# A change to a kernel

A Trainium2 kernel in Tile for eight cores. Each change is traced through the code before it is run; then its result is given, and at the end why.

## The inputs

From the reference program:

~~~python
kernel_name = 'mk_cond_resid_d2_seqx_r2_fb6e60'
~~~

The reference program's inputs, by name, type and shape, before any split over the cores:

~~~text
x: bfloat16 [8, 512, 512]
cond_1024: bfloat16 [8, 512]
L0_cond_Wx: bfloat16 [512, 2048]
L0_cond_Wh: bfloat16 [512, 2048]
L0_cond_b: bfloat16 [2048]
L1_cond_conv_b: bfloat16 [512]
L1_cond_Wp: bfloat16 [512, 128]
L1_cond_bp: bfloat16 [128]
L1_cond_Ws: bfloat16 [512, 64]
L1_cond_bs: bfloat16 [64]
L1_cond_A_log: bfloat16 [64]
L1_cond_dt_log: bfloat16 [64]
L1_cond_Wo: bfloat16 [64, 512]
L1_cond_bo: bfloat16 [512]
~~~

## The kernel

This version passes the check below.

~~~python
import ml_dtypes
import numpy as np
import concourse.bass as bass
from concourse import mybir
from concourse.libnrt import (
    PhysicalAddress,
    get_dma_mask_from_physical,
    logical_to_physical_core_id,
)
BF = mybir.dt.bfloat16
F16 = mybir.dt.float16
F32 = mybir.dt.float32
AF = mybir.ActivationFunctionType
ALU = mybir.AluOpType
ET = mybir.EngineType
P = 128
B, T, D, H = 8, 512, 512, 512
L = 11
NC = -(-T // L)
TP = NC * L
K = 8
KT = D // P
J0 = 4
ROUNDS = 3
S0 = 2
SW = NC + S0 + 1
NW = NC + 1
QW = [sum(1 for c in range(NC) if c * L + j < T) for j in range(L)]
QO = [sum(QW[:j]) for j in range(L)]
CQ = [0, 12, 24, 35, 47]
SEGS = [(0, 6, 47), (6, 11, 46)]
PE_A = ("x1 x0 x3 x2 X1 X0 k21 k22 k20 k00 k02 k12 k32 k30 k11 k10 k13 k31 k01 k33 k03 k23 "
        "O21 O31 O11 O01 O20 O10 O00 O30")
ACT_A = "s2 t2 s0 t0 s1 t1 t3 s3 o1 c2 o0 c0 c1 c3"
DVE_A = "p2 p0 s2 p1 s0 p3 s1 s3 h2 h0 h1 h3"
PE_F = ("x3 x2 x1 k20 k21 k22 O21 k02 k00 k10 k12 k30 k33 k32 O31 O11 k01 O01 k23 k31 k11 k13 O10 O30 O00 k03 O20 "
        "c0 c2 c1 c3")
ACT_F = "t2 s2 s0 t0 t1 s1 t3 s3 c2 o1 o0 c0 c1 c3"
DVE_F = "b0 a1 p2 s2 p0 a0 p1 s0 p3 s1 h2 s3 h0 h1 h3"
ORDER_A, ORDER_F = (PE_A, ACT_A, DVE_A), (PE_F, ACT_F, DVE_F)
H_F = [int(o[1]) for o in DVE_F.split() if o[0] == "h"]
NPAIR = [2, 1, 1, 1, 1, 1, 1]
TOL = 2.0 ** -7
def input_shard_spec():
    return {"x": (("core_a", "core_b", "hbm"), None, None)}
def kernel(tc, ins, outs):
    nc = tc.nc
    out = outs[0]
    x = ins["x"]
    pid = nc.gpsimd.partition_id()
    with tc.sbuf_pool(name="w", bufs=1) as wp, tc.sbuf_pool(name="s", bufs=2) as sp, \
            tc.psum_pool(name="ps", bufs=1) as pp:
        def sb(shape, dt, name):
            return wp.tile(shape, dt, name=name)
        def ps(shape, dt, tag):
            return pp.tile(shape, dt, name=tag)
        ident = sb([P, P], BF, "ident")
        ident_d = nc.inline_tensor(np.eye(P).astype(ml_dtypes.bfloat16), name="ident_tab")
        nc.sync.dma_start(out=ident[:], in_=ident_d[:])
        warm = sb([P, 512], BF, "warm")
        nc.vector.memset(warm[:], 0.0)
        xn = sb([P, 4, D], BF, "xn")
        xr = x[0].rearrange("(i p) d -> p i d", p=P)
        for i in range(0, 4, 2):
            nc.sync.dma_start(out=xn[:, i:i + 2], in_=xr[:, i:i + 2])
        Wx = sb([P, KT, 4 * H], BF, "Wx")
        Wh = sb([P, KT, 4 * H], BF, "Wh")
        wxr = ins["L0_cond_Wx"].rearrange("(k p) n -> p k n", p=P)
        whr = ins["L0_cond_Wh"].rearrange("(k p) n -> p k n", p=P)
        rows = sb([16, P], BF, "rows")
        rows5 = sb([5, P], BF, "rows5")
        rows64 = sb([2, 64], BF, "rows64")
        bsr = sb([1, 64], BF, "bsr")
        condr = sb([8, D], BF, "condr")
        for lo, hi in ((0, 1), (1, 2), (2, 4)):
            nc.sync.dma_start(out=Wx[:, :, lo * H:hi * H], in_=wxr[:, :, lo * H:hi * H])
        nc.scalar.dma_start(out=rows[:], in_=ins["L0_cond_b"].rearrange("(r p) -> r p", p=P))
        nc.scalar.dma_start(out=rows64[0:1, :], in_=ins["L1_cond_A_log"].rearrange("(r p) -> r p", p=64))
        nc.scalar.dma_start(out=rows64[1:2, :], in_=ins["L1_cond_dt_log"].rearrange("(r p) -> r p", p=64))
        nc.sync.dma_start(out=condr[:], in_=ins["cond_1024"][:, :])
        nc.sync.dma_start(out=rows5[0:4, :], in_=ins["L1_cond_conv_b"].rearrange("(r p) -> r p", p=P))
        nc.sync.dma_start(out=rows5[4:5, :], in_=ins["L1_cond_bp"].rearrange("(r p) -> r p", p=P))
        nc.sync.dma_start(out=bsr[:], in_=ins["L1_cond_bs"].rearrange("(r p) -> r p", p=64))
        for lo, hi in ((0, 2), (2, 4)):
            nc.sync.dma_start(out=Wh[:, lo:hi, :], in_=whr[:, lo:hi, :])
        Wp = sb([P, KT, P], BF, "Wp")
        nc.sync.dma_start(out=Wp[:], in_=ins["L1_cond_Wp"].rearrange("(k p) n -> p k n", p=P))
        Ws = sb([P, KT, P], BF, "Ws")
        nc.gpsimd.memset(Ws[:], 0.0)
        nc.sync.dma_start(out=Ws[:, :, 0:64], in_=ins["L1_cond_Ws"].rearrange("(k p) n -> p k n", p=P))
        Wo = sb([65, D], BF, "Wo")
        nc.sync.dma_start(out=Wo[0:64, :], in_=ins["L1_cond_Wo"][:, :])
        nc.sync.dma_start(out=Wo[64:65, :], in_=ins["L1_cond_bo"].rearrange("(r p) -> r p", r=1))
        def spin(n, tag):
            pw = ps([P, 512], F32, tag)
            for _ in range(n):
                nc.tensor.matmul(pw[:], lhsT=warm[:, 0:P], rhs=warm[:], start=True, stop=True)
        Hs = [[sb([P, SW], F16, f"h{g}_{p}") for p in range(2)] for g in range(KT)]
        GC = [sb([P, 2, SW], F16, f"gc{g}") for g in range(KT)]
        x1 = [sb([P, L, NW], BF, f"x1_{g}") for g in range(KT)]
        x1t = [sb([P, NC, L], BF, f"x1t_{g}") for g in range(KT)]
        for g in range(KT):
            nc.gpsimd.memset(GC[g][:], 0.0)
        xT = sb([P, KT, NC, L], BF, "xT")
        xTf = xT[:].rearrange("p k c j -> p k (c j)")
        nc.gpsimd.memset(xTf[:, :, T:TP], 0.0)
        scr = sb([P, 2], F32, "scr")
        cols = sb([P, 16], F32, "cols")
        bpc = sb([P, 1], F32, "bpc")
        c64 = sb([64, 3], F32, "c64")
        cbT = sb([P, KT], BF, "cbT")
        condT = sb([P, KT, 8], F32, "condT")
        sps = sb([64, 2], F32, "sps")
        def transpose_x():
            nc.scalar.activation(scr[:, 0:1], warm[:, 0:1], AF.Softplus)
            spin(7, "g3")
            for i in range(4):
                px = ps([P, KT, P], BF, f"g{i}")
                for k in range(KT):
                    nc.tensor.transpose(px[:, k, :], xn[:, i, k * P:(k + 1) * P], ident[:])
                if i % 2:
                    nc.scalar.copy(xTf[:, :, i * P:(i + 1) * P], px[:])
                else:
                    nc.vector.tensor_copy(xTf[:, :, i * P:(i + 1) * P], px[:])
            spin(4, "u")
        def small_a():
            p6 = ps([64, 4], BF, "g1")
            nc.tensor.transpose(p6[:, 0:2], rows64[:], ident[0:2, 0:2])
            nc.vector.tensor_copy(c64[:, 0:2], p6[:, 0:2])
            nc.scalar.activation(sps[:], c64[:, 0:2], AF.Softplus)
            nc.scalar.activation(scr[0:64, 0:1], sps[:, 0:1], AF.Sigmoid)
            pt = ps([P, 16], BF, "g0")
            nc.tensor.transpose(pt[:], rows[:], ident[0:16, 0:16])
            nc.vector.tensor_copy(cols[:], pt[:])
        def small_b():
            pc = ps([P, KT, 8], BF, "g2")
            for k in range(KT):
                nc.tensor.transpose(pc[:, k, :], condr[:, k * P:(k + 1) * P], ident[0:8, 0:8])
            nc.vector.tensor_copy(condT[:], pc[:])
            for g in range(KT):
                for p in range(2):
                    nc.gpsimd.tensor_copy(Hs[g][p][:, 1:2], condT[:, g, bass.ds(pid, 1)])
            p5 = ps([P, 6], BF, "g3")
            nc.tensor.transpose(p5[:, 0:5], rows5[:], ident[0:5, 0:5])
            nc.vector.tensor_copy(cbT[:], p5[:, 0:4])
            nc.vector.tensor_copy(bpc[:], p5[:, 4:5])
            pbs = ps([64, 2], BF, "g1")
            nc.tensor.transpose(pbs[:, 0:1], bsr[:], ident[0:1, 0:1])
            nc.vector.tensor_copy(c64[:, 2:3], pbs[:, 0:1])
        dec1 = sb([64, 1], F32, "dec1")
        decay = sb([64, P], F32, "decay")
        def params():
            nc.gpsimd.tensor_mul(dec1[:], sps[:, 0:1], sps[:, 1:2])
            nc.gpsimd.tensor_scalar(dec1[:], dec1[:], -1.0, 1.0, ALU.mult, ALU.add)
            nc.gpsimd.memset(decay[:], 1.0)
            nc.gpsimd.tensor_scalar_mul(decay[:], decay[:], dec1[:])
        xw = sb([P, L, 4 * KT, NC], BF, "xw")
        XB = ["proj", "u", "o0", "o1"]
        def slot(g, gate):
            return 12 + g if gate == 2 else 3 * g + min(gate, 2)
        def xproj(po, m, j0, j1, start):
            g, gate = m % 4, m // 4
            for k in range(KT):
                nc.tensor.matmul(po, lhsT=Wx[:, k, gate * H + g * P:gate * H + (g + 1) * P],
                                 rhs=xT[:, k, :, j0:j1], start=start and k == 0, stop=(k == KT - 1),
                                 skip_group_check=True)
        def xevac(po, m, j0, j1):
            g, gate = m % 4, m // 4
            bias = cols[:, gate * 4 + g:gate * 4 + g + 1]
            dst = xw[:, j0:j1, slot(g, gate), :]
            src = po.rearrange("p c j -> p j c")
            if m % 2:
                nc.vector.tensor_scalar_add(dst, src, bias)
            else:
                nc.scalar.activation(dst, src, AF.Identity, bias=bias)
        manual = tc.manual_schedule(engines={ET.PE, ET.Activation, ET.DVE})
        manual.__enter__()
        transpose_x()
        small_a()
        for m in range(16):
            px = ps([P, NC, L - J0], F32, XB[m % 4])
            xproj(px[:], m, J0, L, True)
            xevac(px[:], m, J0, L)
            if m == 11:
                small_b()
                params()
        manual.__exit__(None, None, None)
        Wc = sb([P, KT, K, P], BF, "Wc")
        def fold(k, tap):
            nc.gpsimd.tensor_scalar_mul(Wc[:, k, tap, :], Wp[:, k, :], condT[:, k, tap:tap + 1])
        steps = [(0, j) for j in range(J0, L)] + [(r, j) for r in range(1, ROUNDS) for j in range(L)]
        pproj = pu = None
        def conv(j, k):
            for tap in range(K):
                jo = j + K - 1 - tap
                sh = jo // L
                jo %= L
                w = QW[jo]
                nc.tensor.matmul(pproj[:, QO[jo] + sh:QO[jo] + w], lhsT=Wc[:, k, tap, :],
                                 rhs=x1[k][:, j, 0:w - sh],
                                 start=conv.first and tap == 0, stop=(j == L - 1 and conv.n == KT - 1 and tap == K - 1),
                                 skip_group_check=True)
            nc.tensor.matmul(pu[:, QO[j]:QO[j] + QW[j]], lhsT=Ws[:, k, :], rhs=x1[k][:, j, 0:QW[j]],
                             start=conv.first, stop=(j == L - 1 and conv.n == KT - 1),
                             skip_group_check=True)
            conv.first = False
            conv.n = (conv.n + 1) % KT
        conv.first = True
        conv.n = 0
        pairs = [0, 2, 4, 6, 12, 14, 8, 10]
        ones = sb([P, 1], BF, "ones")
        nc.gpsimd.memset(ones[:], 1.0)
        signs = sb([P, 4, P], BF, "signs")
        for k, f in enumerate((1.0, 0.5, -1.0, -0.5)):
            nc.gpsimd.tensor_scalar_mul(signs[:, k, :], ident[:], f)
        okf = sb([P, 2], BF, "okf")
        mx = sb([P, 2], F32, "mx")
        oki = sb([1, 1], mybir.dt.int32, "oki")
        okn = sb([1, 1], F32, "okn")
        okr = sb([1, 16], F32, "okr")
        nc.gpsimd.memset(okr[:], 0.0)
        ends = sb([P, 2, KT, NC], F16, "ends")
        def end(cur, w, g):
            return (GC[g][:, 1] if w else Hs[g][cur])[:, S0:S0 + NC - 1]
        def residual(pd, cur, w):
            for n, g in enumerate(H_F):
                nc.tensor.matmul(pd[:, g], lhsT=signs[:, 2 + w, :], rhs=ends[:, w, g, 0:NC - 1],
                                 start=n == 0, stop=False, skip_group_check=True)
                nc.tensor.matmul(pd[:, g], lhsT=signs[:, w, :], rhs=end(cur, w, g),
                                 start=False, stop=n == KT - 1, skip_group_check=True)
        def step(cur, j, first, last, npair, order):
            pe, act, dve = order
            off = S0 - 1 if j == 0 else S0
            if first:
                gp = [xw[:, j, 3 * g:3 * g + 3] for g in range(KT)]
                op_ = [xw[:, j, 12 + 2 * o:14 + 2 * o] for o in range(2)]
            else:
                gp = [ps([P, 3, NC], F32, f"g{g}")[:] for g in range(KT)]
                op_ = [ps([P, 2, NC], F32, f"o{o}")[:] for o in range(2)]
            fresh = {("x", g) for g in range(KT)} | {("X", o) for o in range(2)}
            left = {t + str(g): KT for t in "kO" for g in range(KT)}
            for op in pe.split():
                a = int(op[1])
                if op[0] in "xX" and not first:
                    dst = (gp[a] if op[0] == "x" else op_[a]).rearrange("p a c -> p (a c)")
                    lo, n = (3 * a, 3) if op[0] == "x" else (12 + 2 * a, 2)
                    nc.tensor.matmul(dst, lhsT=ident[:], rhs=xw[:, j, lo:lo + n].rearrange("p a c -> p (a c)"),
                                     start=True, stop=False, skip_group_check=True)
                    fresh.discard((op[0], a))
                elif op[0] in "kO" and not first:
                    b = int(op[2])
                    left[op[0] + op[2]] -= 1
                    if op[0] == "k":
                        blocks = [(gp[b][:, i], gate, b) for i, gate in enumerate((0, 1, 3))]
                    else:
                        blocks = [(op_[b][:, i], 2, 2 * b + i) for i in range(2)]
                    for dst, gate, g in blocks:
                        key = ("x" if op[0] == "k" else "X", b)
                        nc.tensor.matmul(dst, lhsT=Wh[:, a, gate * H + g * P:gate * H + (g + 1) * P],
                                         rhs=Hs[a][1 - cur][:, off:off + NC],
                                         start=key in fresh, stop=left[op[0] + op[2]] == 0, skip_group_check=True)
                        fresh.discard(key)
                elif op[0] == "c" and last and j > 0:
                    conv(j - 1, a)
            late = []
            for _ in range(npair):
                m = pairs.pop(0)
                po = ps([P, 2, NC, J0], F32, XB[len(pairs) % 2])
                for i in range(2):
                    xproj(po[:, i], m + i, 0, J0, i == 0)
                late += [(po[:, i], m + i) for i in range(2)]
            gt, og, ab, tcn = {}, {}, {}, {}
            lag = []
            def add(eng, g):
                eng.tensor_add(x1[g][:, j, 0:NC], xT[:, g, :, j], Hs[g][cur][:, S0:S0 + NC])
            act, dve = act.split(), [op for op in dve.split() if not first or op[0] not in "ab"]
            done = set()
            added = {op[1] for op in dve if op[0] == "b"}, {op[1] for op in dve if op[0] == "a"}
            def wait(op):
                if op[0] == "c":
                    return "s" + op[1] not in done
                return op[1] in added[op[0] == "o"] and ("a" if op[0] == "o" else "b") + op[1] not in done
            while act or dve:
                while act and not wait(act[0]):
                    op = act.pop(0)
                    g = int(op[1])
                    if op[0] == "s":
                        gt[g] = sp.tile([P, 2, NW], F16, name=f"gt{g}")
                        nc.scalar.activation(gt[g][:, :, 0:NC], gp[g][:, 0:2], AF.Sigmoid)
                    elif op[0] == "t":
                        nc.scalar.activation(GC[g][:, 0, off:off + NC], gp[g][:, 2], AF.Tanh)
                    elif op[0] == "o":
                        og[g] = sp.tile([P, 2, NW], F16, name=f"og{g}")
                        nc.scalar.activation(og[g][:, :, 0:NC], op_[g], AF.Sigmoid)
                    else:
                        tcn[g] = sp.tile([P, NW], F16, name=f"tc{g}")
                        nc.scalar.activation(tcn[g][:, 0:NC], GC[g][:, 1, S0:S0 + NC], AF.Tanh)
                    done.add("a" + op)
                while dve:
                    op = dve[0]
                    g = int(op[1])
                    if op[0] in "ab":
                        n, lo = (3, 3 * g) if op[0] == "b" else (2, 12 + 2 * g)
                        t = sp.tile([P, n, NW], F32, name=f"pre{op}")
                        src = gp if op[0] == "b" else op_
                        nc.vector.tensor_add(t[:, :, 0:NC], src[g], xw[:, j, lo:lo + n])
                        src[g] = t[:, :, 0:NC]
                        done.add(op)
                        dve.pop(0)
                        continue
                    need = {"p": {"as" + op[1], "at" + op[1]}, "s": set(),
                            "h": {"ac" + op[1], f"ao{g // 2}"}}[op[0]]
                    if not need <= done:
                        break
                    dve.pop(0)
                    if op[0] == "p":
                        ab[g] = sp.tile([P, 2, NW], F16, name=f"ab{g}")
                        nc.vector.tensor_mul(ab[g][:, :, 0:NC], gt[g][:, :, 0:NC], GC[g][:, :, off:off + NC])
                    elif op[0] == "s":
                        nc.vector.tensor_add(GC[g][:, 1, S0:S0 + NC], ab[g][:, 0, 0:NC], ab[g][:, 1, 0:NC])
                        done.add(op)
                    else:
                        nc.vector.tensor_mul(Hs[g][cur][:, S0:S0 + NC], og[g // 2][:, g % 2, 0:NC], tcn[g][:, 0:NC])
                        if last and (j < L - 1 or g == H_F[0]):
                            add(nc.gpsimd, g)
                        elif last:
                            for q in lag:
                                add(nc.vector, q)
                            lag[:] = [g]
            for g in lag:
                add(nc.vector, g)
            for po, m in late:
                xevac(po, m, 0, J0)
            if last:
                for g in H_F:
                    nc.gpsimd.tensor_copy(x1t[g][:, :, j], x1[g][:, j, 0:NC])
        folds = [(k, tap) for k in range(KT) for tap in range(K)]
        mine = [sb([P, D], BF, f"mine{i}") for i in range(4)]
        every = [sb([P, B, D], BF, f"every{i}") for i in range(4)]
        Bt = sb([64, TP], BF, "Bt")
        Ct = sb([64, TP], BF, "Ct")
        v = sb([64, TP], BF, "v")
        st = sb([64, T], F32, "st")
        y = sb([65, T], BF, "y")
        nc.gpsimd.memset(y[64:65], 1.0)
        pbias = sb([P, 1], F32, "pbias")
        def ssm(cur, check):
            def tmaj(t, j0, j1, w):
                return t[:].rearrange("p (c j) -> p j c", j=L)[:, j0:j1, 0:w]
            def qmaj(t, lo, hi, j0, j1, w):
                return t[lo:hi, QO[j0]:QO[j0] + (j1 - j0) * w].rearrange("p (j c) -> p j c", c=w)
            def vout(j0, j1, w):
                nc.vector.scalar_tensor_tensor(tmaj(v, j0, j1, w), qmaj(pu, 0, 64, j0, j1, w), c64[:, 2:3],
                                               tmaj(Bt, j0, j1, w), ALU.add, ALU.mult)
            def spb(j0, j1, w):
                nc.scalar.activation(tmaj(Bt, j0, j1, w), qmaj(pproj, 0, 64, j0, j1, w), AF.Softplus, bias=pbias[0:64])
            def tanhc(i):
                c0, c1 = CQ[i], CQ[i + 1]
                for j0, j1, w in SEGS:
                    hi = min(c1, w)
                    nc.scalar.activation(tmaj(Ct, j0, j1, hi)[:, :, c0:], qmaj(pproj, 64, 128, j0, j1, w)[:, :, c0:hi],
                                         AF.Tanh, bias=pbias[64:128])
            def scan(i):
                s = slice(i * P, (i + 1) * P)
                nc.vector.tensor_tensor_scan(st[:, s], decay[:], v[:, s], 0.0 if i == 0 else st[:, i * P - 1:i * P],
                                             ALU.mult, ALU.add)
            def yout(i):
                s = slice(i * P, (i + 1) * P)
                nc.vector.scalar_tensor_tensor(y[0:64, s], st[:, s], sps[:, 1:2], Ct[:, s], ALU.mult, ALU.mult)
                nc.tensor.matmul(po[i][:], lhsT=y[:, s], rhs=Wo[:], start=False, stop=True, skip_group_check=True)
            def evac(i):
                if i % 2:
                    nc.vector.tensor_copy(mine[i][:], po[i][:])
                else:
                    nc.scalar.copy(mine[i][:], po[i][:])
            nc.scalar.activation(scr[:, 1:2], warm[:, 0:1], AF.Softplus)
            if check:
                pd = [ps([P, KT, NC - 1], F32, f"o{w}") for w in range(2)]
                residual(pd[1], cur, 1)
                nc.vector.tensor_reduce(mx[:, 1:2], pd[1][:], mybir.AxisListType.XY, ALU.max, apply_absolute_value=True)
            for n, k in enumerate(H_F):
                if check and n == KT - 2:
                    residual(pd[0], cur, 0)
                conv(L - 1, k)
            if check:
                nc.vector.tensor_reduce(mx[:, 0:1], pd[0][:], mybir.AxisListType.XY, ALU.max, apply_absolute_value=True)
                nc.vector.tensor_scalar(okf[:], mx[:], TOL, None, ALU.is_le)
            for seg in SEGS:
                spb(*seg)
                vout(*seg)
            po = [ps([P, D], F32, f"g{i}") for i in range(4)]
            for i in range(4):
                for k in H_F:
                    nc.tensor.matmul(po[i][:, k * P:(k + 1) * P],
                                     lhsT=x1t[k][:].rearrange("p c j -> p (c j)")[:, i * P:(i + 1) * P],
                                     rhs=ident[:], start=(k == H_F[0]), stop=False, skip_group_check=True)
                if check and i == 0:
                    pok = ps([1, 2], F32, "o1")
                    nc.tensor.matmul(pok[:], lhsT=ones[:], rhs=okf[:], start=True, stop=True)
                    nc.vector.tensor_copy(okr[:, 0:2], pok[:])
            if check:
                spin(4, "o0")
            scan(0)
            scan(1)
            tanhc(0)
            yout(0)
            scan(2)
            tanhc(1)
            yout(1)
            scan(3)
            evac(0)
            tanhc(2)
            yout(2)
            evac(1)
            tanhc(3)
            yout(3)
            evac(2)
            evac(3)
        with tc.manual_schedule(engines={ET.PE, ET.Activation, ET.DVE}):
            for n, (r, j) in enumerate(steps):
                last = r == ROUNDS - 1
                if last and j == 0:
                    pproj = ps([P, T], F32, "proj")
                    pu = ps([P, T], F32, "u")
                step(n % 2, j, n == 0, last, NPAIR[n] if n < len(NPAIR) else 0,
                     ORDER_F if n and not r or last and j > 0 else ORDER_A)
                if r == ROUNDS - 2 and j == L - 1:
                    for w in (1, 0):
                        for g in range(KT):
                            nc.gpsimd.tensor_copy(ends[:, w, g, 0:NC - 1], end(n % 2, w, g))
                if r == 0 and not pairs or r == 1:
                    for _ in range(4):
                        if folds:
                            fold(*folds.pop(0))
                if r == 1 and j == 0:
                    pb = ps([P, 1], F32, "proj")
                    for k in range(KT):
                        nc.tensor.matmul(pb[:], lhsT=Wp[:, k, :], rhs=cbT[:, k:k + 1],
                                         start=(k == 0), stop=(k == KT - 1))
                    nc.vector.tensor_add(pbias[:], pb[:], bpc[:])
            ssm(n % 2, True)
        flags = sb([1, B, 16], F32, "flags")
        manual = tc.manual_schedule(engines={ET.SP, ET.DVE})
        manual.__enter__()
        with tc.collective(replica_groups=[list(range(8))], shared_outs=[e[:] for e in every] + [flags[:]],
                           sems=5) as cc:
            cc.remote_dma_broadcast_einops(flags[:], okr[:], remote_sem=cc.sems[4], repeat="R p f -> S p R f")
            cc.wait_inc(cc.sems[4], 16, acquire=[flags[:]])
            nc.vector.tensor_reduce(okn[:], flags[:], mybir.AxisListType.XY, ALU.add)
            nc.vector.tensor_copy(oki[:], okn[:])
            for arm in tc.SwitchCoreId([ET.Pool, ET.SP], n=128):
                rank = arm.logical % 8
                base = arm.logical - rank
                phys = [logical_to_physical_core_id(base + r, arm.node_id_4, trn_type="TRN2") for r in range(8)]
                if rank:
                    pa = PhysicalAddress.from_phys(phys[0], node_id=arm.node_id_4)
                    for i in range(4):
                        cc.remote_dma(every[i][:, rank, :], mine[i][:], remote_sem=cc.sems[i],
                                      pid=pa.pnc, routing_id=pa.rid,
                                      dma_engine_mask=get_dma_mask_from_physical(phys[rank], phys[0]))
                else:
                    cc.wait_entry_barrier(synchronizes=[e[:] for e in every])
                    total = sum(bin(get_dma_mask_from_physical(phys[r], phys[0])).count("1") for r in range(1, 8))
                    for i in range(4):
                        nc.sync.dma_start(out=out[0, i * P:(i + 1) * P, :], in_=mine[i][:])
                    for i in range(4):
                        cc.wait_inc(cc.sems[i], total, acquire=[every[i][:]])
                        nc.sync.dma_start(out=out[1:B, i * P:(i + 1) * P, :].rearrange("b p d -> p b d"),
                                          in_=every[i][:, 1:B, :])
        ok = nc.values_load(oki[:], min_val=0, max_val=2 * B * P)
        manual.__exit__(None, None, None)
        with tc.If(ok < 2 * B * P):
            with tc.For_i(0, NC):
                for j in range(L):
                    step((j + 1) % 2, j, False, False, 0, ORDER_A)
                for g in range(KT):
                    nc.vector.tensor_copy(Hs[g][0][:, S0:S0 + NC], Hs[g][1][:, S0:S0 + NC])
            conv.first = True
            for j in range(L):
                step((j + 1) % 2, j, False, True, 0, ORDER_F)
            ssm(1, False)
            with tc.collective(replica_groups=[list(range(8))], shared_outs=[e[:] for e in every], sems=4) as cc:
                for i in range(4):
                    cc.remote_dma_broadcast_einops(every[i][:], mine[i][:], remote_sem=cc.sems[i],
                                                   repeat="R p d -> S p R d")
                for i in range(4):
                    cc.wait_inc(cc.sems[i], 16, acquire=[every[i][:]])
            for i in range(4):
                nc.scalar.dma_start(out=out[:, i * P:(i + 1) * P, :].rearrange("b p d -> p b d"), in_=every[i][:])
~~~

## The check

Each version is built for the chip and then run in the instruction-level simulator with its race detector on. The run must end, and the outputs must be finite and agree with the reference within bounds. A version can fail by a data race, a semaphore race, a deadlock, NaN or inf, wrong values, a read of memory that it has not written, or a refusal by the build. The simulator fills memory that was never written with NaN and refuses most reads of bytes that still belong to an earlier tile. Tile gives a tile its slot at its first write; tiles of one tag take their slots in the order in which the code first writes them, while other ready work may be reordered; a deadlock over slots is found when the kernel is built.

## Change 1, to the kernel above

~~~diff
--- before.py
+++ after.py
@@ -33,8 +33,7 @@
         "O21 O31 O11 O01 O20 O10 O00 O30")
 ACT_A = "s2 t2 s0 t0 s1 t1 t3 s3 o1 c2 o0 c0 c1 c3"
 DVE_A = "p2 p0 s2 p1 s0 p3 s1 s3 h2 h0 h1 h3"
-PE_F = ("x3 x2 x1 k20 k21 k22 O21 k02 k00 k10 k12 k30 k33 k32 O31 O11 k01 O01 k23 k31 k11 k13 O10 O30 O00 k03 O20 "
-        "c0 c2 c1 c3")
+PE_F = ("x3 x2 x1 k20 k21 k22 O21 k02 k00 k10 k12 k30 k33 k32 O31 O11 k01 O01 k23 k31 k11 k13 O10 O30 O00 k03 O20")
 ACT_F = "t2 s2 s0 t0 t1 s1 t3 s3 c2 o1 o0 c0 c1 c3"
 DVE_F = "b0 a1 p2 s2 p0 a0 p1 s0 p3 s1 h2 s3 h0 h1 h3"
 ORDER_A, ORDER_F = (PE_A, ACT_A, DVE_A), (PE_F, ACT_F, DVE_F)
@@ -190,21 +189,29 @@
             nc.gpsimd.tensor_scalar_mul(Wc[:, k, tap, :], Wp[:, k, :], condT[:, k, tap:tap + 1])
         steps = [(0, j) for j in range(J0, L)] + [(r, j) for r in range(1, ROUNDS) for j in range(L)]
         pproj = pu = None
-        def conv(j, k):
-            for tap in range(K):
-                jo = j + K - 1 - tap
-                sh = jo // L
-                jo %= L
+        def conv(j, k, n=1):
+            def mm(po, lhsT, jo, sh, ji, m):
                 w = QW[jo]
-                nc.tensor.matmul(pproj[:, QO[jo] + sh:QO[jo] + w], lhsT=Wc[:, k, tap, :],
-                                 rhs=x1[k][:, j, 0:w - sh],
-                                 start=conv.first and tap == 0, stop=(j == L - 1 and conv.n == KT - 1 and tap == K - 1),
+                nc.tensor.matmul(po[:, QO[jo]:QO[jo] + m * w].rearrange("p (j c) -> p j c", c=w)[:, :, sh:], lhsT=lhsT,
+                                 rhs=x1[k][:, ji:ji + m, 0:w - sh], start=mm.first, stop=mm.last,
                                  skip_group_check=True)
-            nc.tensor.matmul(pu[:, QO[j]:QO[j] + QW[j]], lhsT=Ws[:, k, :], rhs=x1[k][:, j, 0:QW[j]],
-                             start=conv.first, stop=(j == L - 1 and conv.n == KT - 1),
-                             skip_group_check=True)
+                mm.first = False
+            mm.last = False
+            for po, taps in ((pproj, [(K - 1 - tap, Wc[:, k, tap, :]) for tap in range(K)]), (pu, [(0, Ws[:, k, :])])):
+                mm.first = conv.first
+                for a, lhsT in taps:
+                    outs_ = [((j + i + a) % L, (j + i + a) // L, j + i) for i in range(n)]
+                    last = j + n == L and conv.n == KT - 1 and a == 0
+                    if n == 2 and outs_[0][1] == outs_[1][1] and QW[outs_[0][0]] == QW[outs_[1][0]]:
+                        mm.last = last
+                        mm(po, lhsT, *outs_[0], 2)
+                    else:
+                        for o in outs_:
+                            mm.last = last and o is outs_[-1]
+                            mm(po, lhsT, *o, 1)
             conv.first = False
-            conv.n = (conv.n + 1) % KT
+            if j + n == L:
+                conv.n = (conv.n + 1) % KT
         conv.first = True
         conv.n = 0
         pairs = [0, 2, 4, 6, 12, 14, 8, 10]
@@ -239,6 +246,13 @@
                 op_ = [ps([P, 2, NC], F32, f"o{o}")[:] for o in range(2)]
             fresh = {("x", g) for g in range(KT)} | {("X", o) for o in range(2)}
             left = {t + str(g): KT for t in "kO" for g in range(KT)}
+            late = []
+            for _ in range(npair):
+                m = pairs.pop(0)
+                po = ps([P, 2, NC, J0], F32, XB[len(pairs) % 2])
+                late += [(po[:, i], m + i) for i in range(2)]
+            if late:
+                xproj(*late[0], 0, J0, True)
             for op in pe.split():
                 a = int(op[1])
                 if op[0] in "xX" and not first:
@@ -260,15 +274,11 @@
                                          rhs=Hs[a][1 - cur][:, off:off + NC],
                                          start=key in fresh, stop=left[op[0] + op[2]] == 0, skip_group_check=True)
                         fresh.discard(key)
-                elif op[0] == "c" and last and j > 0:
-                    conv(j - 1, a)
-            late = []
-            for _ in range(npair):
-                m = pairs.pop(0)
-                po = ps([P, 2, NC, J0], F32, XB[len(pairs) % 2])
-                for i in range(2):
-                    xproj(po[:, i], m + i, 0, J0, i == 0)
-                late += [(po[:, i], m + i) for i in range(2)]
+            for po, m in late[1:]:
+                xproj(po, m, 0, J0, False)
+            if last and j > 1:
+                for k in H_F if j == L - 1 else H_F[2:] if j % 2 else H_F[:2]:
+                    conv(j - 2 - j % 2, k, 2)
             gt, og, ab, tcn = {}, {}, {}, {}
             lag = []
             def add(eng, g):
@@ -368,6 +378,9 @@
                 s = slice(i * P, (i + 1) * P)
                 nc.vector.scalar_tensor_tensor(y[0:64, s], st[:, s], sps[:, 1:2], Ct[:, s], ALU.mult, ALU.mult)
                 nc.tensor.matmul(po[i][:], lhsT=y[:, s], rhs=Wo[:], start=False, stop=True, skip_group_check=True)
+            def store(i):
+                if check:
+                    nc.scalar.dma_start(out=out[0, i * P:(i + 1) * P, :], in_=mine[i][:])
             def evac(i):
                 if i % 2:
                     nc.vector.tensor_copy(mine[i][:], po[i][:])
@@ -410,12 +423,15 @@
             scan(3)
             evac(0)
             tanhc(2)
+            store(0)
             yout(2)
             evac(1)
             tanhc(3)
             yout(3)
             evac(2)
             evac(3)
+            for i in range(1, 4):
+                store(i)
         with tc.manual_schedule(engines={ET.PE, ET.Activation, ET.DVE}):
             for n, (r, j) in enumerate(steps):
                 last = r == ROUNDS - 1
@@ -423,7 +439,7 @@
                     pproj = ps([P, T], F32, "proj")
                     pu = ps([P, T], F32, "u")
                 step(n % 2, j, n == 0, last, NPAIR[n] if n < len(NPAIR) else 0,
-                     ORDER_F if n and not r or last and j > 0 else ORDER_A)
+                     ORDER_F if r == 0 and n or r == 1 and j == 0 or last and j > 1 else ORDER_A)
                 if r == ROUNDS - 2 and j == L - 1:
                     for w in (1, 0):
                         for g in range(KT):
@@ -462,8 +478,6 @@
                     cc.wait_entry_barrier(synchronizes=[e[:] for e in every])
                     total = sum(bin(get_dma_mask_from_physical(phys[r], phys[0])).count("1") for r in range(1, 8))
                     for i in range(4):
-                        nc.sync.dma_start(out=out[0, i * P:(i + 1) * P, :], in_=mine[i][:])
-                    for i in range(4):
                         cc.wait_inc(cc.sems[i], total, acquire=[every[i][:]])
                         nc.sync.dma_start(out=out[1:B, i * P:(i + 1) * P, :].rearrange("b p d -> p b d"),
                                           in_=every[i][:, 1:B, :])
~~~

### Trace

1. The hunks in order.
 - `PE_F` loses its `c` tokens.
 - `conv` takes `n` and can merge two time slots into one matmul. It touches banks `proj` and `u`, plus `x1`, `Wc` and `Ws`.
 - In `step`, the `late` tiles (tags `u`, `proj`) are made before the PE list. `late[0]` is projected first with start True.
 - After the PE list, `late[1:]` is projected with start False, and `conv(j - 2 - j % 2, k, 2)` is called.
 - `store(i)` sends `mine[i]` to `out[0, ...]` from the scalar queue inside `ssm`.
 - `ORDER_F` / `ORDER_A` are selected for different steps.
 - The `nc.sync` stores of `mine[i]` are removed from the rank 0 arm.

2. Constants. T=512, L=11, NC=47. c=46 gives 506+j<512 only for j<6, so QW is 47 for j=0..5 and 46 for j=6..10. QO is 0, 47, 94, 141, 188, 235, 282, 328, 374, 420, 466, and the last slot ends at 512. `H_F` is [2, 0, 1, 3].

3. Does the new `conv` cover every (slot, k) once? In the last round, j=2 calls conv(0) for k=2,0, and j=3 calls conv(0) for k=1,3. j=4,5 call conv(2), j=6,7 call conv(4), and j=8,9 call conv(6). At j=10, `H_F if j == L - 1` calls conv(8) for all four. `ssm` then runs conv(10) with n=1. Slots 0..10 are each covered once per k.
 The slots read are at most j-1 (j=2 reads slots 0,1; j=10 reads 8,9). Those are written by `add` in steps already traced, so coverage and freshness hold.

4. Is the merged AP right? For j=0, a=7, `outs_` is (7,0,0),(8,0,1), both width 46. The output is `pproj[:, 328:420]` viewed as [P,2,46], and the rhs is `x1[k][:, 0:2, 0:46]`. For j=4, a=0 the targets are 4,5 with width 47: columns 188:282, shape [P,2,47].
 For j=4, a=1 the targets are 5 and 6 with widths 47 and 46, so the pair is split. For j=4, a=6 the targets are 10 and 0 with different `sh`, also split. For j=8, a=7 the targets are 4,5 with sh=1: [:, :, 1:] is 2x46 and the rhs is 0:46. Shapes match everywhere tried.

5. Flags in `conv`. `mm.first = conv.first` is set per bank, and `mm` clears it after one matmul. So `pproj` gets start on its first matmul and `pu` on its own first. Later columns overwrite where the bit is clear and add where it is set, as the Trainium skill's PSUM page states. a=0 writes all columns of every slot, so none is left unwritten. `last` is reached only when `j + n == L`, with `conv.n` counting 0..3 in `ssm`. The fallback sets `conv.first = True` again, and `conv.n` is back to 0 after four calls. This hunk closes.

6. The moved projections. `NPAIR = [2, 1, 1, 1, 1, 1, 1]` and `pairs = [0, 2, 4, 6, 12, 14, 8, 10]`. Step n=0 has npair=2. The first pop gives m=0 with len(pairs)=7, so the tag is XB[1]="u". The second pop gives m=2 with len 6, so the tag is XB[0]="proj". `late` becomes (u[:,0],0), (u[:,1],1), (proj[:,0],2), (proj[:,1],3).
 Before, each pair ran `xproj(po[:, i], m + i, 0, J0, i == 0)`, so m=0 and m=2 each began with a clear of their own bank. Now `xproj(*late[0], 0, J0, True)` covers m=0 only. `xproj(po, m, 0, J0, False)` covers m=1, 2 and 3.

7. Is a missing start for m=2 harmless? m=1 shares bank `u` with m=0, so it finds its columns' bits clear and overwrites. m=2 is the first matmul of a new tile in bank `proj`. In `xproj`, `start=start and k == 0` is False for all four k.
 The previous user of `proj` is the opening loop with m=12, `ps([P, NC, L - J0], F32, XB[m % 4])`, which has 47*7=329 columns. Its first matmul had start, so bits are set on columns 0..328. Nothing in between clears the bank: `xevac` is a ScalarE or VectorE read, and the matmuls of m=13, 14, 15, 0 and 1 use tags `u`, `o0` and `o1`. The new tile has 2*47*4=376 columns.
 All four k of m=2 (columns 0..187) therefore add onto the m=12 projection. m=3 (columns 188..375) adds on 188..328 and overwrites then adds on 329..375. `skip_group_check=True` leaves the group check off.

8. Does the stale sum reach the output? `xevac(po, m, 0, J0)` writes it to `xw[:, 0:4, slot(g, 0), :]` for g=2 and g=3. Those columns are read at j=0..3 of rounds 1 and 2 through `x` matmuls or `b`/`a` adds. Later steps never rewrite them. The stale values are finite m=12 preactivations of other time slots, of the same scale as the right values. The hidden states and final output for g=2,3 are wrong.
 The residual test cannot rescue this: it compares successive sweeps that use the same wrong `xw`, and the fallback reads the same `xw`.

9. Do the other steps suffer? Steps n=1..6 have npair=1. `late[0]` starts the bank and `late[1]` fills disjoint columns of it, which is correct.

10. Can the earlier `late[0]` stall for ever? At n=1 the tag is `u`, whose previous tile is evacuated by `xevac` at the end of step 0. Those evacuations need only step 0 matmuls, already ahead in PE order. No cycle appears. `pproj` takes `proj` after `pb`, which is read by `nc.vector.tensor_add(pbias[:], ...)` in round 1.

11. Order selection. r=1, j=0 now uses `ORDER_F`: `x0`, `X0` and `X1` are absent from PE, and `b0`, `a1`, `a0` add `xw` in their place. `fresh` gives start to the first `k` or `O` matmul of those banks. r=2, j=1 uses `ORDER_A`, which has all `x`/`X` tokens. Both are complete.

12. Stores. `store(0)` follows `evac(0)`, and stores 1..3 follow all evacuations; the DMA reads `mine[i]` through a tracked dependency. The ACT queue waits on DVE only for `evac(1)` and `evac(3)`, which do not depend on those stores. The removed sync stores carried no wait for the later `wait_inc`. The fallback's rewrite of `out` is a tracked DRAM write.

13. Weighing. The certain fault is step 7: m=2 and m=3 accumulate onto the earlier tile's columns in bank `proj` on every schedule. With written-bits followed, the sum is finite and wrong. The less likely form is the simulator refusing that accumulate as a read of an earlier tile's bytes. No build refusal, cycle or race was found ahead of it. The forecast is wrong values.

Verdict before the run: it gives wrong values (chance of passing: 4 in 100).

### Result

The version read memory that it had not written, or went out of bounds.

~~~text
concourse.bass_interp.WorkerFailure: Worker process crashed during simulation: 1 (exit code 1), 2 (exit code 1), 3 (exit code 1), 4 (exit code 1), 5 (exit code 1), 6 (exit code 1), 7 (exit code 1), 8 (exit code 1)
Worker 1 raised RuntimeError: Attempt to read data for psum tensor proj_378 (id: 29) accessed memory that's potentially conflicting with
- proj_320 (line 55, id: 24)
(The other workers' errors are in this exception's `raised`, and on stderr.)
~~~

## Trying a fix

Step 7 found this fault: at step n=0 the m=2 tile in bank `proj` gets no start. The message likely names that tile as `proj_378` and the opening loop's m=12 tile as `proj_320`. Line 55 is likely the shared `pp.tile` call. The refusal is step 13's less likely form.

~~~diff
--- before.py
+++ after.py
@@ -276,5 +276,5 @@
                         fresh.discard(key)
             for po, m in late[1:]:
-                xproj(po, m, 0, J0, False)
+                xproj(po, m, 0, J0, m % 2 == 0)
             if last and j > 1:
                 for k in H_F if j == L - 1 else H_F[2:] if j % 2 else H_F[:2]:
~~~

Every entry of `pairs` is even, so m=2 clears its bank before writing, while odd m overwrites the disjoint second half of its tile. At n=1..6 `late[1:]` holds only an odd m, so nothing changes there. No tile, space or order is added. The remaining risk is a fault that the first stop hid, in the merged `conv` views or the scalar-queue stores; both trace clean, so a pass is likely. Chance of passing: 88 in 100.

The patched version passed the check.

The pass confirms that the missing start for m=2 caused the refusal, and the check met no second fault behind it; the patched version was not run on a chip. The patch cures the fault, adds no wait and gives up no part of the change. Storing a start flag with each entry of `late` would do the same. The merged `conv`, the new orders and the moved stores passed together; no run tested one of them alone.

## Why change 1 failed

The deciding rule starts from the check's text: the simulator refuses most reads of bytes that still belong to an earlier tile. As the message shows, a matmul's add is such a read where the written-bit was set by an earlier tile and the new tile has not yet written or cleared there. Before the change, `xproj(po[:, i], m + i, 0, J0, i == 0)` gave every new tile its own start.

A chip would be harmed too (not run): the Trainium skill's PSUM page says a matmul without `first_mm` adds where the bit is set, giving finite wrong sums in `xw`.

The trace in hindsight. Steps 6 and 7 reached the cause with right numbers; step 13 went wrong: "The less likely form is the simulator refusing that accumulate as a read of an earlier tile's bytes." It assumed that following the written-bits makes the stale add an ordinary sum that runs on to the output comparison. Step 7 had already shown that the bytes added onto were the previous `proj` tile's. The refusal comes at that matmul, long before any output exists, so the forecast should have been a refused read, the failure met first.

Step 8 is too narrow: "for g=2,3 are wrong". The recurrent `k` and `O` matmuls take `Hs[a]` of every a into every block, and the output sums over all k, so all groups would be disturbed (not run). Step 8 is also wrong to name the `b`/`a` adds as readers of the spoiled columns: these are slots 6 and 9 of `xw`, which only the `x2` and `x3` matmuls of both orders read, while `b0` reads slots 0..2 and `a0` and `a1` read slots 12..15. The patched version's pass bears out the coverage and flags of `conv` in steps 3 to 5.

To carry over. When a change merges or moves the first matmuls of several PSUM tiles, check that each new tile's first matmul has start set. If it lacks it over columns whose written-bit an earlier tile set, and the new tile has not yet written or cleared there, this simulator refuses the accumulate as a stale read before any wrong value is compared.
